# A change to a kernel

A Trainium2 kernel in Tile. Each change is traced through the code before it is run; then its result is given, and at the end why.

## The inputs

From the reference program:

~~~python
kernel_name = 'mk_conv_seq_d2_conv_nhwc96_6575f0'
~~~

The reference program's inputs, by name, type and shape:

~~~text
x: float32 [4, 128, 96, 96]
L0_conv_g_w: float32 [64, 128]
L0_conv_g_b: float32 [64]
L0_conv_theta_w: float32 [64, 128]
L0_conv_theta_b: float32 [64]
L0_conv_phi_w: float32 [64, 128]
L0_conv_phi_b: float32 [64]
L0_conv_W_w: float32 [128, 64]
L0_conv_W_b: float32 [128]
L0_conv_bn_gamma: float32 [128]
L0_conv_bn_beta: float32 [128]
L0_conv_bn_mean: float32 [128]
L0_conv_bn_var: float32 [128]
L1_conv_g_w: float32 [64, 128]
L1_conv_g_b: float32 [64]
L1_conv_theta_w: float32 [64, 128]
L1_conv_theta_b: float32 [64]
L1_conv_phi_w: float32 [64, 128]
L1_conv_phi_b: float32 [64]
L1_conv_W_w: float32 [128, 64]
L1_conv_W_b: float32 [128]
L1_conv_bn_gamma: float32 [128]
L1_conv_bn_beta: float32 [128]
L1_conv_bn_mean: float32 [128]
L1_conv_bn_var: float32 [128]
~~~

## The kernel

This version passes the check below. Parts that the changes do not touch are left out, as marked.

~~~python
from contextlib import ExitStack
import concourse.bass as bass
import concourse.tile as tile
from concourse import mybir
from concourse.bass import ts
from concourse.masks import make_identity
from concourse._compat import with_exitstack
F32 = mybir.dt.float32
I32 = mybir.dt.int32
AF = mybir.ActivationFunctionType
ALU = mybir.AluOpType
AX = mybir.AxisListType
PSUM = bass.MemoryType.PSUM
P = 128
B, C, CI, H, W = 4, 128, 64, 96, 96
HW = H * W
NK = (H // 2) * (W // 2)
QT = 512
NQ = HW // QT
KT = 128
NKT = NK // KT
GT = 6
CC = 4 * W
BN_EPS = 1e-5
PARAMS = ["g_w", "g_b", "theta_w", "theta_b", "phi_w", "phi_b", "W_w", "W_b",
          "bn_gamma", "bn_beta", "bn_mean", "bn_var"]
PT = 2 * QT
NP = HW // PT
KB = 2
NB = NKT // KB
FIRST = 7
NU = 4
UB = 3
UN = 4 * W
UK = UN // 4
TB = NKT // 2
STEPS = (8, 9, 11, 12, 14, 17, 20, 23)
THETAS = 6
CENTRED = (3, 6)
ALONE = (1, 10)
LOADS = (4, 12)
STORE = 3
DRAIN = 15
FOLDS = (8, 9, 11, 12, 15), (17, 18, 20, 21, 24)
LAST_FOLDS = (8, 9, 11, 12, 17)
HALVES = (11, 1)
KEPT = 13
TURN = 9
AHEAD = 14
NORM, PROJECT = (1, 11), (3, 13)
PREPARE = (1, 4, 10)
SQ = 32
EXPS = 5
WARM = (6, 3)
CYCLE = 2 * NB
ORDER = ((0, 0), (1, 0), (0, 1), (2, 0), (1, 1), (3, 0), (2, 1), (3, 1))
SHIFT = 35.0
SUM_MIN, SUM_MAX = 1e-20, 1e30
@with_exitstack
def shifted_blocks(ctx: ExitStack, tc: tile.TileContext, x: bass.AP, layers, out: bass.AP):
    nc = tc.nc
    const = ctx.enter_context(tc.tile_pool(name="const", bufs=1))
    prep = ctx.enter_context(tc.tile_pool(name="prep", bufs=1))
    xp = ctx.enter_context(tc.tile_pool(name="xp", bufs=3))
    kvp = ctx.enter_context(tc.tile_pool(name="kvp", bufs=2))
    work = ctx.enter_context(tc.tile_pool(name="work", bufs=2))
    rowp = ctx.enter_context(
        tc.tile_pool(name="rowp", bufs=2, space=bass.MemoryType.DRAM)
    )
    heldp = ctx.enter_context(
        tc.tile_pool(name="heldp", bufs=1, space=bass.MemoryType.DRAM)
    )
    ps_sc = ctx.enter_context(tc.tile_pool(name="ps_sc", bufs=2, space=PSUM))
    ps_av = ctx.enter_context(tc.tile_pool(name="ps_av", bufs=1, space=PSUM))
    ps_misc = ctx.enter_context(tc.tile_pool(name="ps_misc", bufs=2, space=PSUM))
# ... lines 76 to 78 left out
    kept = const.tile([P, UN], F32, name="kept")
    ident, first_rows, late_rows = (kept[:, ts(i, P)] for i in range(3))
    make_identity(nc, ident)
    eps = const.tile([P, 1], F32, name="eps")
    nc.vector.memset(eps, BN_EPS)
    flag = const.tile([1, 1], I32, name="flag")
    nshift = const.tile([P, 1], F32, name="nshift")
    nc.vector.memset(nshift, -SHIFT)
    ones = const.tile([P, CI], F32, name="ones")
    nc.vector.memset(ones, 1.0)
    notes = const.tile([P, len(ORDER) * NP, 2], F32, name="notes")
    nc.vector.memset(notes, 0.0)
    stage = const.tile([P, NK], F32, name="stage")
    pooled = const.tile([P, 2, UB * UK], F32, name="pooled")
    sums = [const.tile([P, 2, UN], F32, name=f"sums_{i}") for i in range(2)]
    parts = const.tile([P, SQ], F32, name="parts")
    nc.vector.memset(parts, 1.0)
    limits = const.tile([P, 2], F32, name="limits")
    for i, limit in enumerate((SUM_MAX, 1.0 / SUM_MIN)):
        nc.vector.memset(limits[:, i : i + 1], limit)
    def new_x(b):
        return xp.tile([C, HW], F32, tag="x", name=f"x_{b}")
    def load_part(b, xt, i, n):
        src = x[b].rearrange("c h w -> c (h w)")
        nc.sync.dma_start(out=xt[:, ts(i, HW // n)], in_=src[:, ts(i, HW // n)])
    def load_x(b, n=6):
        xt = new_x(b)
        for i in range(n):
            load_part(b, xt, i, n)
        return xt
    def as_row(src):
        return src.rearrange("(o c) -> o c", o=1)
    def transposed(src, rows, cols, name, ps=None):
        if ps is None:
            ps = ps_misc.tile([P, QT], F32, tag="misc", name=f"{name}_ps")
        nc.tensor.transpose(ps[:cols, :rows], src, ident[:rows, :rows])
        t = const.tile([cols, rows], F32, name=name)
        nc.vector.tensor_copy(t, ps[:cols, :rows])
        return t
    def turned(dst, src):
        squares = [(i, j) for i in range(src.shape[0] // SQ) for j in range(src.shape[1] // SQ)]
        def step(some):
            for i, j in some:
                nc.vector.transpose(dst[ts(j, SQ), ts(i, SQ)], src[ts(i, SQ), ts(j, SQ)])
        return [lambda n=n: step(squares[n : n + 4]) for n in range(0, len(squares), 4)]
    class Layer:
        def __init__(self, l, p):
            self.l, self.p, self.col = l, p, {}
        def load_gphi(self, engines):
            self.gphi_nat = prep.tile([2 * CI, C], F32, tag="gphi_nat", name=f"gphi_nat_{self.l}")
            for i, key in enumerate(("g", "phi")):
                engines[i].dma_start(out=self.gphi_nat[ts(i, CI), :], in_=self.p[f"{key}_w"])
        def load_theta(self, engine):
            self.theta_nat = prep.tile([CI, C], F32, tag="theta_nat", name=f"theta_nat_{self.l}")
            engine.dma_start(out=self.theta_nat, in_=self.p["theta_w"])
        def load_W(self, engine):
            self.W_nat = prep.tile([C, CI], F32, tag="W_nat", name=f"W_nat_{self.l}")
            engine.dma_start(out=self.W_nat, in_=self.p["W_w"])
            self.g_b = prep.tile([C, CI], F32, tag="g_b", name=f"g_b_{self.l}")
            engine.dma_start(out=self.g_b, in_=self.p["g_b"].partition_broadcast(C))
        def make_std(self):
            self.std = prep.tile([C, 1], F32, name=f"std_{self.l}")
            nc.scalar.activation(self.std, self.col["bn_var"], AF.Sqrt, bias=eps)
        def make_gphi(self):
            self.gphi = transposed(self.gphi_nat, 2 * CI, C, f"gphiT_{self.l}")
        def make_theta(self, ps=None):
            self.theta = transposed(self.theta_nat, CI, C, f"thetaT_{self.l}", ps=ps)
        def make_scale(self):
            nc.vector.reciprocal(self.inv, self.std)
            nc.vector.tensor_mul(self.inv, self.inv, self.col["bn_gamma"])
            nc.vector.tensor_scalar(self.W_bn, self.W_nat, self.inv, None, ALU.mult)
        def steps_gphi(self):
            self.gphi = const.tile([C, 2 * CI], F32, name=f"gphiT_{self.l}")
            return turned(self.gphi, self.gphi_nat)
        def steps_mixed(self):
            low, high = slice(0, CI), slice(CI, P)
            g, phi = slice(0, CI), slice(CI, 2 * CI)
            m = self.mixed = const.tile([P, 7, CI], F32, name=f"mixed_{self.l}")
            w, theta = self.gphi, self.theta
            sub, add = nc.vector.tensor_sub, nc.vector.tensor_add
            def crossed():
                nc.scalar.copy(m[low, 3, :], theta[high])
                nc.scalar.copy(m[high, 1:3, :], w[low].rearrange("p (i c) -> p i c", i=2))
                nc.scalar.copy(m[high, 5, :], theta[low])
            def lower():
                sub(m[low, 1, :], w[low, g], w[low, phi])
                sub(m[low, 2, :], w[low, g], m[low, 3, :])
                sub(m[low, 4, :], w[low, g], theta[low])
                sub(m[low, 6, :], m[low, 1, :], theta[low])
                add(m[low, 5, :], m[low, 6, :], m[low, 3, :])
                sub(m[high, 0, :], w[high, g], m[high, 1, :])
            def upper():
                for i in (1, 2):
                    sub(m[high, i, :], m[high, i, :], w[high, phi])
                sub(m[high, 3, :], w[high, g], w[high, phi])
                sub(m[high, 4, :], w[high, g], theta[high])
                sub(m[high, 5, :], m[high, 5, :], theta[high])
            def crossed_again():
                nc.scalar.copy(m[high, 6, :], m[low, 6, :])
                nc.scalar.copy(m[low, 0, :], m[high, 0, :])
            def last():
                add(m[high, 6, :], m[high, 6, :], w[high, phi])
            return [crossed, lower, upper, crossed_again, last]
        def steps_theta(self):
            self.theta = const.tile([C, CI], F32, name=f"thetaT_{self.l}")
            return turned(self.theta, self.theta_nat)
        def steps_W(self):
            self.W = const.tile([2 * CI, C], F32, name=f"WT_{self.l}")
            self.W_bn = prep.tile([C, CI], F32, tag="W_bn", name=f"W_bn_{self.l}")
            self.inv = prep.tile([C, 1], F32, name=f"inv_{self.l}")
            twice = lambda: nc.scalar.copy(self.W[CI:, :], self.W[:CI, :])
            return [self.make_scale] + turned(self.W[:CI, :], self.W_bn) + [twice, self.make_shift]
        def make_shift(self):
            nc.vector.tensor_mul(self.g_b, self.g_b, self.W_bn)
            through = prep.tile([C, 1], F32, name=f"through_{self.l}")
            nc.vector.tensor_reduce(through, self.g_b, AX.X, ALU.add)
            shift = const.tile([C, 1], F32, name=f"shift_{self.l}")
            nc.vector.tensor_sub(shift, self.col["W_b"], self.col["bn_mean"])
            nc.vector.scalar_tensor_tensor(
                shift, shift, self.inv, self.col["bn_beta"], op0=ALU.mult, op1=ALU.add
            )
            nc.vector.tensor_add(shift, shift, through)
            self.shift = shift
    def columns(wanted, name, engine, rows=None):
        rows_given = rows
        if rows is None:
            rows = prep.tile([SQ, C], F32, name=f"rows_{name}")
        nc.vector.memset(rows, 0.0)
        for i, (w, key) in enumerate(wanted):
            n = w.p[key].shape[0]
            if n < C and rows_given is None:
                engine.dma_start(
                    out=rows[i : i + 1, :].rearrange("o (h n) -> o h n", n=n),
                    in_=as_row(w.p[key]).unsqueeze(1).to_broadcast([1, C // n, n]),
                )
                continue
            for h in range(C // n):
                engine.dma_start(out=rows[i : i + 1, ts(h, n)], in_=as_row(w.p[key]))
        def make(between=None):
            cols = const.tile([C, SQ if between is None else len(wanted)], F32, name=f"cols_{name}")
            for step in turned(cols if between is None else between, rows):
                step()
            if between is not None:
                nc.vector.tensor_copy(cols, between[:, : len(wanted)])
            for i, (w, key) in enumerate(wanted):
                w.col[key] = cols[:, i : i + 1]
        return make
    def two_banks(name):
        return [ps_misc.tile([P, QT], F32, tag="misc", name=f"{name}_{i}") for i in range(2)]
    def crosswise(part, take):
        def half(step):
            for c in range(2):
                for i in range(2):
                    out, lhsT, rhs = part(i, ts(i ^ step, CI), c)
                    nc.tensor.matmul(out, lhsT=lhsT, rhs=rhs, start=step == 0, stop=step == 1)
        return (lambda: half(0)), (lambda: half(1)), take
    class Block:
        def __init__(self, xt, w, store, name):
            self.xt, self.w, self.store, self.name = xt, w, store, name
            self.whole, self.gphi = False, stage
        def begin_keys(self):
            name = self.name
            self.phi = kvp.tile([P, NK], F32, tag="phi", name=f"phi_{name}")
            self.gT = kvp.tile([P, NKT, CI], F32, tag="gT", name=f"gT_{name}")
            self.centre = kvp.tile([P, 1], F32, tag="centre", name=f"centre_{name}")
            if not self.whole:
                self.thetas = rowp.tile([P, HW // 2], F32, tag="thetas", name=f"thetas_{name}")
        def keys_of(self, k, c, h):
            if self.whole:
                return self.phi[ts(h, CI), ts(2 * k + c, CI)]
            plane = h if k < TB else 1 - h
            return self.planes()[ts(h, CI), plane, ts(2 * (k % TB) + c, CI)]
        def planes(self):
            return self.phi.rearrange("p (i n) -> p i n", i=2)
        def chunk(self, k, rows):
            first, height, left, width = ((0, 8, 0, 64), (8, 8, 0, 64), (0, 16, 64, 32))[k % 3]
            first += k // 3 * 16
            pixels = self.xt[rows, :].rearrange("p (h w) -> p h w", w=W)
            return pixels[:, first : first + height, left : left + width]
        def pool(self, k, ps):
            w = self.chunk(k, slice(0, CI)).shape[2] // 2
            nc.vector.tensor_reduce(
                self.gphi[:, ts(k, KT)].rearrange("p (h w) -> p h w", w=w),
                ps.rearrange("p (h a w b) -> p h w a b", a=2, b=2, w=w),
                AX.XY,
                ALU.max,
            )
        def products(self, k, ps, upper=True, lower=True):
            pixels = self.chunk(k, slice(0, P))
            n = pixels.shape[1] // 2
            some = slice(0 if upper else n, 2 * n if lower else n)
            cols = slice(0 if upper else QT // 2, QT if lower else QT // 2)
            for c in range(2):
                nc.tensor.matmul(
                    ps[ts(c, CI), cols], lhsT=self.w.gphi[:, ts(c, CI)],
                    rhs=pixels[:, some, :], start=True, stop=True,
                )
        def banks(self, j):
            if j % 2 == 0:
                return two_banks(f"gphi_ps_{self.name}_{j}")
            ps = ps_sc.tile([P, PT], F32, tag="sc", name=f"gphi_ps_{self.name}_{j}")
            return [ps[:, ts(i, QT)] for i in range(2)]
        def pooled(self, j):
            pss = self.banks(j)
            for step in (self.products, self.pool):
                for i in range(2):
                    step(j * KB + i, pss[i])
        def pooled_first(self):
            pss = self.banks(0) + self.banks(1)
            self.products(0, pss[0])
            self.products(2, pss[2], lower=False)
            self.pool(0, pss[0])
            self.products(1, pss[1])
            self.pool(1, pss[1])
            self.products(2, pss[2], upper=False)
            self.products(3, pss[3])
            return pss[2:]
        def chunks(self, j):
            pss = two_banks(f"gphi_ps_{self.name}_{j}")
            def part(i, rows, c):
                return (
                    pss[i][ts(c, CI), :], self.w.gphi[rows, ts(c, CI)],
                    self.chunk(j * KB + i, rows),
                )
            def take():
                for i in range(2):
                    self.pool(j * KB + i, pss[i])
            return crosswise(part, take)
        def centring(self, n):
            centre, gphi = self.centre, self.gphi
            nc.vector.tensor_reduce(centre[CI:, :], gphi[CI:, : n * KT], AX.X, ALU.add)
            nc.vector.tensor_scalar(
                centre[CI:, :], centre[CI:, :], -1.0 / (n * KT), None, ALU.mult
            )
        def centred(self, keys):
            nc.scalar.activation(
                self.phi[CI:, keys], self.gphi[CI:, keys], AF.Identity, bias=self.centre[CI:, :]
            )
        def copied(self, keys):
            nc.scalar.copy(self.phi[:CI, keys], self.phi[CI:, keys])
        def batch(self, j):
            self.centred(ts(j, KB * KT))
            self.copied(ts(j, KB * KT))
        def square(self, i, k):
            tiles = ts(i, GT)
            g = self.gphi[:CI, :].rearrange("p (t k) -> p t k", k=KT)
            for c in range(CI // 32):
                nc.vector.transpose(
                    self.gT[ts(k, 32), tiles, ts(c, 32)], g[ts(c, 32), tiles, ts(k, 32)]
                )
    class Unit:
        def __init__(self, blk, u):
            self.blk, self.u, self.name = blk, u, f"{blk.name}_{u}"
            self.s = stage.rearrange("p (i n) -> p i n", n=UN)
            self.opens = u % 2 == 0
            self.steps = (
                (self.shared, self.shared_sum), (self.second, self.second_sum),
                (self.third, self.third_sum), (self.fourth, self.fourth_sum),
                (self.fifth, self.fifth_sum), (self.sixth, self.sixth_sum),
                (self.seventh, self.seventh_sum), (self.eighth, self.eighth_sum),
            )
        def columns(self, j):
            return ts(UB * self.u + j, UN)
        def pixels(self, j, rows, u=None):
            halves = self.blk.xt[rows, :].rearrange("p (c n) -> p c n", c=2)
            return halves[:, :, ts(UB * (self.u if u is None else u) + j, UN)]
        def build(self):
            low, high = slice(0, CI), slice(CI, P)
            one, two = sums
            def load(dst, src):
                return lambda: nc.sync.dma_start(out=dst(), in_=src())
            def add(dst, src):
                return lambda: nc.gpsimd.dma_start(out=dst(), in_=src(), accum_op=ALU.add)
            def x(j, rows):
                return lambda: self.pixels(j, rows)
            def of(tile, rows):
                return lambda: tile[rows]
# ... lines 356 to 373 left out
        def both(self, *some):
            self.pss = two_banks(f"unit_ps_{self.name}")
            self.A, self.B = (ps[:, :UN] for ps in self.pss)
            for c in range(2):
                for bank, (lhsT, rhs) in zip(self.pss, some):
                    nc.tensor.matmul(
                        bank[ts(c, CI), :UN], lhsT=lhsT, rhs=rhs[:, c, :], start=True, stop=True
                    )
        def mixed(self, rows, i):
            return self.blk.w.mixed[rows, i, :]
        def shared(self):
            low, high = slice(0, CI), slice(CI, P)
            self.both(
                (self.mixed(low, 0), sums[1][low]), (self.mixed(high, 0), self.pixels(0, high))
            )
        def shared_sum(self):
            nc.scalar.copy(self.s[:, 5, :], self.B)
            nc.scalar.copy(kept, self.A)
        def second(self):
            low, high = slice(0, CI), slice(CI, P)
            self.both(
                (self.mixed(low, 1), self.pixels(1, low)), (self.mixed(high, 2), sums[1][high])
            )
            nc.scalar.copy(self.s[:, 4, :], self.A)
        def second_sum(self):
            nc.vector.tensor_add(self.s[:, 3, :], self.s[:, 4, :], self.B)
        def third(self):
            low, high = slice(0, CI), slice(CI, P)
            self.both(
                (self.blk.w.gphi[low, :CI], sums[0][low]), (self.mixed(high, 1), sums[0][high])
            )
            nc.scalar.copy(self.s[:, 1, :], self.A)
        def third_sum(self):
            first = self.s[:, 5, :] if self.opens else kept
            nc.vector.tensor_add(self.s[:, 5, :], first, self.A)
            nc.vector.tensor_sub(self.s[:, 2, :], self.s[:, 1, :], self.B)
            nc.vector.tensor_add(self.s[:, 3, :], self.s[:, 3, :], self.s[:, 2, :])
        def fourth(self):
            low, high = slice(0, CI), slice(CI, P)
            self.both(
                (self.mixed(low, 4), self.pixels(2, low)),
                (self.mixed(high, 4), self.pixels(2, high)),
            )
            nc.scalar.copy(self.s[:, 0, :], self.A)
        def fourth_sum(self):
            nc.vector.tensor_add(self.s[:, 1, :], self.s[:, 1, :], self.A)
            nc.vector.tensor_add(self.s[:, 5, :], self.s[:, 0, :], self.B)
        def fifth(self):
            low, high = slice(0, CI), slice(CI, P)
            self.both(
                (self.mixed(low, 2), sums[0][low]), (self.blk.w.gphi[high, CI:], sums[0][high])
            )
        def fifth_sum(self):
            nc.vector.tensor_sub(self.s[:, 1, :], self.s[:, 1, :], self.A)
            nc.vector.tensor_sub(self.s[:, 2, :], self.B, self.s[:, 2, :])
            nc.vector.tensor_sub(self.s[:, 0, :], self.s[:, 0, :], self.B)
            nc.vector.tensor_sub(self.s[:, 3, :], self.s[:, 2, :], self.s[:, 4, :])
        def sixth(self):
            low, high = slice(0, CI), slice(CI, P)
            self.both(
                (self.mixed(low, 3), sums[0][low]), (self.mixed(high, 3), self.pixels(1, high))
            )
        def sixth_sum(self):
            bias = self.blk.w.col["theta_b"]
            nc.vector.tensor_add(self.s[:, 2, :], self.s[:, 2, :], self.B)
            nc.vector.scalar_tensor_tensor(
                self.s[:, 3, :], self.A, bias, self.s[:, 1, :], op0=ALU.add, op1=ALU.subtract
            )
            nc.vector.tensor_sub(self.s[:, 4, :], self.s[:, 4, :], self.A)
            nc.vector.scalar_tensor_tensor(
                self.s[:, 5, :], self.s[:, 3, :], bias, self.s[:, 5, :],
                op0=ALU.subtract, op1=ALU.add,
            )
            self.put_theta(2, 3)
        def seventh(self):
            low, high = slice(0, CI), slice(CI, P)
            self.both((self.mixed(low, 5), sums[0][low]), (self.mixed(high, 5), sums[1][high]))
        def seventh_sum(self):
            bias = self.blk.w.col["theta_b"]
            for i, ps in ((1, self.B), (4, self.A)):
                nc.vector.scalar_tensor_tensor(
                    self.s[:, i, :], ps, bias, self.s[:, i, :], op0=ALU.add, op1=ALU.add
                )
            self.put_theta(0, 1)
        def eighth(self):
            low, high = slice(0, CI), slice(CI, P)
            self.both((self.mixed(low, 6), sums[0][low]), (self.mixed(high, 6), sums[0][high]))
        def eighth_sum(self):
            nc.vector.tensor_sub(self.s[:, 4, :], self.s[:, 4, :], self.A)
            nc.vector.tensor_sub(self.s[:, 0, :], self.s[:, 0, :], self.A)
            nc.vector.tensor_add(self.s[:, 0, :], self.s[:, 0, :], self.B)
            self.put_theta(1, 4)
        def put_theta(self, j, i):
            nc.sync.dma_start(out=self.blk.thetas[:, self.columns(j)], in_=self.s[:, i, :])
        def pool(self, side, j, i):
            nc.vector.tensor_reduce(
                pooled[:, side, ts(j, UK)].rearrange("p (h w) -> p h w", w=W // 2),
                self.s[:, i, :].rearrange("p (h a w b) -> p h w a b", a=2, b=2, w=W // 2),
                AX.XY,
                ALU.max,
            )
        def pools(self):
            return [
                (11, lambda: self.pool(0, 0, 5)), (13, lambda: self.pool(1, 0, 3)),
                (16, lambda: self.pool(1, 1, 3)), (18, lambda: self.pool(0, 1, 2)),
                (19, lambda: self.pool(0, 2, 5)), (23, lambda: self.pool(1, 2, 0)),
                (21, lambda: self.square(0)), (22, lambda: self.square(1)),
            ] + ([(23, self.centring), (26, self.spread)] if self.u == 0 else [(24, self.spread)])
        def centring(self):
            centre = self.blk.centre
            nc.vector.tensor_reduce(centre[:CI, :], pooled[:CI, 1, :], AX.X, ALU.add)
            nc.vector.tensor_scalar(
                centre[:CI, :], centre[:CI, :], -1.0 / (UB * UK), None, ALU.mult
            )
        def spread(self):
            src = pooled[:, 1, :].rearrange("p (b k) -> p b k", k=32)
            planes = self.blk.planes().rearrange("p i (t k) -> p i t k", k=KT)
            if self.u == 0:
                nc.scalar.copy(self.blk.centre[CI:, :], self.blk.centre[:CI, :])
            dst = planes[:, :, :, ts(self.u, 32)]
            nc.scalar.activation(dst[:, 0], src, AF.Identity, bias=self.blk.centre)
            for h in range(2):
                nc.scalar.copy(dst[ts(1 - h, CI), 1], dst[ts(h, CI), 0])
        def square(self, side):
            src = pooled[ts(side, CI), 0, :].rearrange("p (b k) -> p b k", k=32)
            for c in range(CI // 32):
                nc.vector.transpose(
                    self.blk.gT[ts(self.u, 32), ts(side, TB), ts(c, 32)], src[ts(c, 32)]
                )
    class Pair:
        def __init__(self, blk, p, number):
            self.blk, self.p, self.number = blk, p, number
            self.name = f"{blk.name}_{p}"
            self.es, self.avs = {}, None
        def runs(self, full):
            if self.blk.whole:
                return full[:, ts(self.p, PT)].rearrange("p (r n) -> p r n", r=2)
            return full.rearrange("p (r n) -> p r n", r=2)[:, :, ts(self.p, QT)]
        def theta(self, ps):
            for h in range(2):
                nc.tensor.matmul(
                    ps[ts(h, CI), :], lhsT=self.blk.w.theta,
                    rhs=self.runs(self.blk.xt)[:, h, :], start=True, stop=True,
                )
        def load_theta(self):
            self.th = work.tile([P, QT], F32, tag="theta", name=f"theta_{self.name}", bufs=3)
            nc.sync.dma_start(out=self.th, in_=self.blk.thetas[:, ts(self.p, QT)])
        def theta_alone(self):
            pss = two_banks(f"theta_ps_{self.name}")
            def make():
                for c in range(2):
                    for r in range(2):
                        nc.tensor.matmul(
                            pss[r][ts(c, CI), :], lhsT=self.blk.w.theta[ts(r, CI), :],
                            rhs=self.runs(self.blk.xt)[ts(r, CI), c, :],
                            start=True, stop=True,
                        )
            def take():
                self.take_theta(pss[0])
                nc.vector.tensor_add(self.th, self.th, pss[1])
            return make, take
        def take_theta(self, ps):
            self.th = work.tile([P, QT], F32, tag="theta", name=f"theta_{self.name}", bufs=3)
            nc.scalar.activation(self.th, ps, AF.Identity, bias=self.blk.w.col["theta_b"])
        def scores(self, k):
            ps = ps_sc.tile([P, PT], F32, tag="sc", name=f"sc_{self.name}_{k}")
# ... lines 540 to 546 left out
            if e is None:
                e = work.tile([P, PT], F32, tag="exp", name=f"exp_{self.name}_{k}", bufs=EXPS)
            nc.scalar.activation(e, ps, AF.Exp, bias=nshift)
            self.es[k] = e
        def add_up(self, k):
            e = self.es[k]
            if k == 1:
                self.sum = work.tile([P, PT], F32, tag="sum", name=f"sum_{self.name}")
                nc.vector.tensor_add(self.sum, self.es[0], e)
            elif k > 1:
                nc.vector.tensor_add(self.sum, self.sum, e)
        def values(self, k):
            if k == 0:
                self.av = ps_av.tile([P, PT], F32, tag="av", name=f"av_{self.name}")
# ... lines 561 to 568 left out
            if k == NKT - 1:
                self.halves = work.tile([P, PT], F32, tag="halves", name=f"halves_{self.name}")
                nc.scalar.copy(self.halves, self.av)
        def last_values(self, i, keys):
            if i == 0 and not self.avs:
                self.avs = two_banks(f"av_{self.name}")
            for k in keys:
                for h in range(2):
                    nc.tensor.matmul(
                        self.avs[i][ts(h, CI), : QT // 2], lhsT=self.blk.gT[:, k, :],
                        rhs=self.es[k][:, ts(2 * i + h, QT // 2)],
                        start=(k == 0), stop=(k == NKT - 1),
                    )
        def folds(self):
# ... lines 583 to 585 left out
            def cross():
                self.turned = work.tile(
                    [P, QT], F32, tag="turned", name=f"turned_{self.name}", bufs=1
                )
                nc.sync.dma_start(out=self.turned[low], in_=self.sum[high, :QT])
                nc.sync.dma_start(out=self.turned[high], in_=self.sum[low, QT:])
            def add():
                for h in range(2):
                    nc.gpsimd.dma_start(
                        out=self.turned[ts(h, CI)], in_=self.sum[ts(h, CI), ts(h, QT)],
                        accum_op=ALU.add,
                    )
            def cross_again():
                for i, j, k in quads:
                    nc.sync.dma_start(
                        out=folded()[ts(i, SQ)], in_=self.turned[ts(j, SQ), ts(k, n)]
                    )
            def add_again():
                for i, j, k in quads:
                    nc.gpsimd.dma_start(
                        out=folded()[ts(i, SQ)], in_=self.turned[ts(i, SQ), ts(k, n)],
                        accum_op=ALU.add,
                    )
            def turn():
# ... lines 610 to 614 left out
                both = work.tile([P, 2, SQ], F32, tag="both", name=f"both_{self.name}", bufs=1)
# ... lines 616 to 618 left out
                if self.number == late:
                    self.rc = work.tile([P, PT], F32, tag="sum", name=f"rc_{self.name}")[:, :QT]
                else:
                    self.rc = self.halves[:, QT:]
                row = rowp.tile([2, QT], F32, tag="row", name=f"row_{self.name}")
                for i in range(P // SQ):
# ... lines 625 to 636 left out
        def turn(self, h):
            if h == 0:
                self.turned = work.tile(
                    [P, QT], F32, tag="turned", name=f"turned_{self.name}", bufs=1
                )
            nc.vector.transpose(self.turned, self.sum[:, ts(h, QT)])
            nc.vector.tensor_reduce(
                parts[:, ts(h, QT // SQ)],
                self.turned.rearrange("p (b k) -> p b k", k=SQ), AX.X, ALU.add,
            )
        def invert(self):
            four = late_rows[:SQ, :].rearrange("p (k q) -> p k q", q=SQ)
            both = work.tile([P, 2, SQ], F32, tag="both", name=f"both_{self.name}", bufs=1)[:SQ]
# ... lines 650 to 656 left out
            self.halves = work.tile([P, PT], F32, tag="halves", name=f"halves_{self.name}")
            self.y, self.rc = (self.halves[:, ts(i, QT)] for i in range(2))
            row = rowp.tile([2, QT], F32, tag="row", name=f"row_{self.name}")
            nc.sync.dma_start(
                out=row.rearrange("h (b k) -> (h b) k", k=SQ), in_=both[:, 1, :]
            )
            for h in range(2):
                nc.sync.dma_start(
                    out=self.rc[ts(h, CI), :].rearrange("p (r n) -> p r n", r=2),
                    in_=row[:, ts(h, QT // 2)].unsqueeze(0).to_broadcast([CI, 2, QT // 2]),
                )
        def add_halves(self):
            self.y = self.halves[:, :QT]
            if self.number < late:
                nc.gpsimd.dma_start(out=self.y, in_=self.halves[:, QT:], accum_op=ALU.add)
            else:
                nc.vector.tensor_add(self.y, self.y, self.halves[:, QT:])
        def normalise(self):
            nc.vector.tensor_mul(self.y, self.y, self.rc)
        def multiply(self):
            if self.number < late:
                self.pss = two_banks(f"W_ps_{self.name}")
            else:
                ps = ps_sc.tile([P, PT], F32, tag="sc", name=f"W_ps_{self.name}")
                self.ps, self.pss = ps, [ps[:, ts(h, QT)] for h in range(2)]
            for c in range(2):
                for h in range(2):
                    nc.tensor.matmul(
                        self.pss[h][ts(c, CI), :], lhsT=self.blk.w.W[ts(h, CI), ts(c, CI)],
                        rhs=self.y[ts(h, CI), :], start=True, stop=True,
                    )
        def add(self):
            here = self.runs(self.blk.xt)
            if self.number < late:
                for h in range(2):
                    nc.scalar.activation(
                        self.halves[:, ts(h, QT)], self.pss[h], AF.Identity,
                        bias=self.blk.w.shift,
                    )
                nc.gpsimd.dma_start(
                    out=here, in_=self.halves.rearrange("p (r n) -> p r n", r=2),
                    accum_op=ALU.add,
                )
            else:
                for h in range(2):
                    dst = here[:, h, :]
                    nc.vector.scalar_tensor_tensor(
                        dst, self.pss[h], self.blk.w.shift, dst, op0=ALU.add, op1=ALU.add
                    )
                self.put()
        def put(self):
            if self.blk.store is not None:
                parts = [slice(0, 2)] if self.number < late - 5 else [slice(0, 1), slice(1, 2)]
                there, here = self.runs(self.blk.store), self.runs(self.blk.xt)
                for r in parts:
                    nc.sync.dma_start(out=there[:, r, :], in_=here[:, r, :])
        def scale(self, i):
            some = ts(i, QT // 2)
            nc.vector.tensor_mul(self.y[:, some], self.avs[i][:, : QT // 2], self.rc[:, some])
        def multiply_half(self, i, ps):
            n = QT // 2
            for c in range(2):
                for h in range(2):
                    nc.tensor.matmul(
                        ps[ts(c, CI), h * QT : h * QT + n],
                        lhsT=self.blk.w.W[ts(h, CI), ts(c, CI)],
                        rhs=self.y[ts(h, CI), ts(i, n)], start=True, stop=True,
                    )
            return ps.rearrange("p (r n) -> p r n", r=2)[:, :, :n]
        def add_half(self, i, ps):
            here, there = (self.runs(t)[:, i, :] for t in (self.blk.xt, self.blk.store))
            halves = here.rearrange("p (r n) -> p r n", r=2)
            nc.vector.scalar_tensor_tensor(
                halves, ps, self.blk.w.shift, halves, op0=ALU.add, op1=ALU.add
            )
            nc.sync.dma_start(out=there, in_=here)
    def thetas(both):
        pss = two_banks(f"theta_ps_{both[0].name}")
        def part(i, rows, c):
            pair = both[i]
            return (
                pss[i][ts(c, CI), :], pair.blk.w.theta[rows, :],
                pair.runs(pair.blk.xt[rows, :])[:, c, :],
            )
        def take():
            for i in range(2):
                both[i].take_theta(pss[i])
        return crosswise(part, take)
    ws = [Layer(l, p) for l, p in enumerate(layers)]
    ws[0].load_gphi((nc.scalar, nc.sync))
    xs = {0: load_x(0, 12)}
    ws[0].load_theta(nc.scalar)
    first_cols = columns(
        [(ws[0], "theta_b"), (ws[0], "bn_var"), (ws[1], "bn_var")], "first", nc.scalar,
        first_rows[:SQ, :],
    )
    nc.scalar.preload_act_table(AF.Sqrt)
    rest = ("bn_gamma", "bn_beta", "bn_mean", "W_b")
    other_cols = columns(
# ... lines 756 to 759 left out
    for b, l in ORDER:
        store = out[b].rearrange("c h w -> c (h w)") if l else None
        blocks.append(Block(None, ws[l], store, f"{b}_{l}"))
    def set_x(n):
        blocks[n].xt = xs[ORDER[n][0]]
    def begin(n):
        blocks[n].begin_keys()
    pairs = [Pair(blk, p, n * NP + p) for n, blk in enumerate(blocks) for p in range(NP)]
    total = len(pairs) * NB
    warm = ps_av.tile([P, PT], F32, tag="av", name="warm_ps")
    idle = nc.const_aps.tensor(1.0, (P, P), F32)
    def busy(n):
        for i in range(n):
            nc.tensor.matmul(warm[:, :P], lhsT=idle, rhs=idle, start=True, stop=True)
    set_x(0)
    blocks[0].whole = True
    begin(0)
    b0 = blocks[0]
    busy(WARM[0])
    ws[0].make_gphi()
    busy(WARM[1])
    for step in ws[0].steps_theta():
        step()
    first_cols(late_rows[:, :SQ])
    second_batch = b0.pooled_first()
    b0.centring(KB)
    b0.batch(0)
    for j in range(1, FIRST):
        if j == 1:
            for i in range(KB):
                b0.pool(KB + i, second_batch[i])
        else:
            b0.pooled(j)
        if j == 3:
            th = ps_sc.tile([P, PT], F32, tag="sc", name="theta_ps_0")[:, :QT]
            pairs[0].theta(th)
            pairs[0].take_theta(th)
        if j >= GT // KB:
            b0.square(0, j - GT // KB)
        if j < FIRST - 1:
            b0.batch(j)
        if j == 1:
            for w in ws:
                w.make_std()
            nc.scalar.preload_act_table(AF.Exp)
    xs[1] = load_x(1)
    after = {8: [other_cols]}
    for i, step in enumerate(ws[0].steps_mixed()):
        after[3 + i] = after.get(3 + i, []) + [step]
    for i, step in enumerate(ws[0].steps_W()):
        after[(10, 11, 12, 13, 17)[i]] = [step]
    after[9] = [lambda: ws[1].load_gphi((nc.sync, nc.sync)), lambda: ws[1].load_theta(nc.sync)]
    after[17] += [lambda: ws[1].load_W(nc.sync)]
    steps = [lambda i=i: late_steps("gphi", i) for i in range(4)]
    steps += [lambda i=i: late_steps("theta", i) for i in range(2)]
    steps += [lambda i=i: late_steps("mixed", i) for i in range(5)]
    steps += [lambda i=i: late_steps("W", i) for i in range(5)]
    made = {}
    def late_steps(what, i):
        if i == 0:
            made[what] = getattr(ws[1], f"steps_{what}")()
        made[what][i]()
    for i, step in enumerate(steps):
        after[CYCLE + i // len(PREPARE) * CYCLE + PREPARE[i % len(PREPARE)]] = [step]
    keys = {4 * j: (0, FIRST + j) for j in range(NB - FIRST)}
    squares = {k: [(1, k)] for k in range(4)} | {5: [(2, k) for k in range(4)]}
    stages, tails = {}, {}
    def later(t, step):
        tails.setdefault(t, []).append(step)
    for n in range(1, len(blocks)):
        first = (n - 1) * NP * NB // CYCLE * CYCLE
        later(first, lambda n=n: set_x(n))
        later(first + STEPS[3], lambda n=n: begin(n))
        for u in range(NU):
            unit, cycle = Unit(blocks[n], u), first + u * CYCLE
            for i, t in enumerate(STEPS):
                if i == 0 and not unit.opens:
                    continue
                assert cycle + t not in stages
                stages[cycle + t] = (unit, i)
            for i, step in unit.build() + unit.pools():
                later(cycle + i, step)
    loads = {
        2 * CYCLE + 7 + i // 2 * CYCLE + i % 2 * 7: (2, i) for i in range(6)
    } | {
        14 * CYCLE + 14 + (i + 1) // 2 * CYCLE - i % 2 * 7: (3, i) for i in range(6)
    }
    late = len(pairs) - 2
    base, spares = total - CYCLE, []
    def kept_exp(number, k):
        first, stop = {late - 1: (KEPT, NKT), late: (0, KEPT), late + 1: (0, NKT)}.get(
            number, (0, 0)
        )
        if not first <= k < stop:
            return None
        if not spares:
            spares.extend(new_x(f"spare_{i}") for i in range(2))
        n = HW // PT
        return spares[k // n][:, ts(k % n, PT)]
    valued = {t: [divmod(2 * (t - 1) + i, NKT) for i in range(KB)] for t in range(1, total)}
    valued |= {base - 3 + i: [(late - 1, KEPT - 3 + i)] for i in range(3)}
    valued |= {
# ... lines 862 to 867 left out
    for t in range(total):
        q, s = 2 * (t // CYCLE), t % CYCLE
        even, odd = pairs[q : q + 2]
        first, second, take = None, *pending
        pending = (None, None)
        unit, stage_of = stages.get(t, (None, None))
        assert unit is None or (t not in keys and second is None)
        if t in keys:
            n, i = keys[t]
            if t == 0:
                second, *held = blocks[n].chunks(i)
            else:
                first, *pending = blocks[n].chunks(i)
        elif t == 2:
            second, take = held
        elif unit:
            first, take = unit.steps[stage_of]
        elif t == THETAS:
            first, *pending = thetas(pairs[1:3])
        elif 0 < q < NP - 1 and s in ALONE:
            second, take = pairs[q + 1 + ALONE.index(s)].theta_alone()
        elif gone and s in PROJECT:
            pair = gone[PROJECT.index(s)]
            second, take = pair.multiply, pair.add
            later(t + STORE, pair.put)
        now, j = divmod(t, NB)
        if s == 0 and q:
            gone = pairs[q - 2 : q]
        if s == 0:
            for pair, at in zip((even, odd), FOLDS) if q < late else [(even, LAST_FOLDS)]:
                for i, step in zip(at, pair.folds()):
                    later(t + i, step)
        for i, at in enumerate(LOADS):
            if s == at and NP - 1 <= q < len(pairs) - 1 - i:
                pairs[q + 1 + i].load_theta()
        if q == late and s == DRAIN:
            nc.gpsimd.drain()
        if t in loads:
# ... lines 906 to 908 left out
            load_part(b, xs[b], i, 6)
        for i in range(KB):
            pairs[now].scores(j * KB + i)
            if i == 0 and first:
                first()
        if second:
            second()
        for i in range(KB):
            pairs[now].add_up(j * KB + i)
            if i == 0 and take:
                take()
        if t == 1:
            b0.batch(FIRST - 1)
        if t in CENTRED:
            b0.batch(FIRST + CENTRED.index(t))
        for n, k in valued.get(t, []):
            pairs[n].values(k)
        for i, pair in enumerate(gone):
            if s == NORM[i]:
                pair.normalise()
        for i, pair in enumerate((even, gone[1] if gone else None)):
            if pair and s == HALVES[i] and pair.number < late:
                pair.add_halves()
        for i, k in squares.get(t, []):
            b0.square(i, k)
        for step in tails.pop(t, []):
            step()
        for step in after.pop(t, []):
            step()
    assert not after and not tails
    def check():
        good = const.tile([P, 2], F32, name="good")
        nc.vector.tensor_reduce(good, notes.rearrange("p n w -> p w n"), AX.X, ALU.add)
        nc.vector.tensor_tensor(good, good, limits, op=ALU.is_le)
        nc.vector.tensor_reduce(parts[:, :1], good, AX.X, ALU.add)
        four = late_rows[:SQ, :].rearrange("p (k q) -> p k q", q=SQ)
        for k in range(P // SQ):
            nc.vector.transpose(four[:, k, :], parts[ts(k, SQ), :])
        nc.vector.tensor_reduce(good[:1, :1], late_rows[:1, :], AX.X, ALU.add)
        nc.vector.tensor_scalar(flag, good[:1, :1], 2 * P - 0.5, None, ALU.is_lt)
    even, odd = pairs[late:]
    for h in range(2):
        odd.turn(h)
    odd.invert()
    even.add_halves()
    even.normalise()
    check()
    odd.last_values(0, range(NKT))
    odd.last_values(1, range(TURN))
    even.multiply()
    odd.last_values(1, range(TURN, AHEAD))
    even.add()
    banks = [
        pool.tile([P, PT], F32, tag=tag, name=f"W_ps_{odd.name}_{i}")
        for i, (pool, tag) in enumerate(((ps_av, "av"), (ps_sc, "sc")))
    ]
    bad = nc.values_load(flag[0:1, 0:1])
    with tc.If(bad > 0) as found:
        general_blocks(
            tc, x, layers, out, heldp, spares, stage, sums, banks + [even.ps],
            [odd.avs[0], even.pss[1]],
        )
    with found.Else():
        odd.last_values(1, range(AHEAD, NKT))
        odd.scale(0)
        first = odd.multiply_half(0, banks[0])
        odd.scale(1)
        second = odd.multiply_half(1, banks[1])
        odd.add_half(0, first)
        odd.add_half(1, second)
def general_blocks(tc: tile.TileContext, x: bass.AP, layers, out: bass.AP, heldp, images_on_chip,
                   stage, sums, wide, narrow):
    nc = tc.nc
    n_blocks = 2 * B
    image, more = images_on_chip
    keys, phi, e, eT = (more[:, ts(i, NK)] for i in range(4))
    phi = phi[:CI, :]
    eT = eT.rearrange("p (k q) -> p k q", q=P)
    used = [0]
    def take(src, *shape):
        n = 1
        for m in shape[1:]:
            n *= m
        used[0] += n
        return src[: shape[0], used[0] - n : used[0]]
    gT = take(stage, P, NKT * CI).rearrange("p (k c) -> p k c", c=CI)
    ident, xt, th, y = (take(stage, n, P) for n in (P, P, CI, CI))
    part = take(stage, C, CC)
    best = take(stage, P, CC // 4)
    cols, tops, eps, inv, shift, top, total = (
        take(stage, P, n) for n in (7, len(wide), 1, 1, 1, 1, 1)
    )
    used[0] = 0
    flat = sums[0].rearrange("p i n -> p (i n)")
    nats = [take(flat, P, C) for _ in range(2)]
    W_nat = take(flat, C, CI)
    used[0] = 0
    flat = sums[1].rearrange("p i n -> p (i n)")
    squares = [take(flat, P, P) for _ in range(3)]
    make_identity(nc, ident)
    nc.gpsimd.memset(eps, BN_EPS)
    def copy(dst, src):
        nc.gpsimd.dma_start(out=dst, in_=src)
    images = heldp.tile([B, C, HW], F32, name="images")
    copy(images, x.rearrange("b c h w -> b c (h w)"))
    n_rows = (P, P, CI, 7)
    at = [sum(n_rows[:i]) for i in range(len(n_rows) + 1)]
    weights = heldp.tile([n_blocks, at[-1], C], F32, name="weights")
    others = heldp.tile([n_blocks, at[-1], C], F32, name="others")
    waiting = heldp.tile([B, C, HW], F32, name="waiting")
    def rows(some, i, j=0, n=None):
        n = n_rows[i] - j if n is None else n
        return weights[some, at[i] + j : at[i] + j + n, :]
    for l, p in enumerate(layers):
        some = slice(l * B, (l + 1) * B)
        def keep(dst, src):
            copy(dst, src.unsqueeze(0).to_broadcast([B, *src.shape]))
        for h, key in enumerate(("g", "phi")):
            keep(rows(some, 0, h * CI, CI), p[f"{key}_w"])
            keep(rows(some, 3, 0, 1)[:, :, ts(h, CI)], p[f"{key}_b"].unsqueeze(0))
            keep(rows(some, 1, h * CI, CI), p["theta_w"])
            keep(rows(some, 3, 1, 1)[:, :, ts(h, CI)], p["theta_b"].unsqueeze(0))
        keep(rows(some, 2), p["W_w"].rearrange("(r a) i -> r (a i)", a=2))
        for i, key in enumerate(("W_b", "bn_gamma", "bn_beta", "bn_mean", "bn_var")):
            keep(rows(some, 3, 2 + i, 1), p[key].unsqueeze(0))
    def turned(src, nrows, ncols, dst):
        ps = narrow[0]
        nc.tensor.transpose(ps[:ncols, :nrows], src, ident[:nrows, :nrows])
        nc.scalar.copy(dst[:ncols, :nrows], ps[:ncols, :nrows])
        return dst[:ncols, :nrows]
    first = slice(0, 1)
    with tc.For_i(0, n_blocks, 1):
        copy(cols, rows(first, 3).rearrange("n r c -> c (n r)"))
        gphi_b, theta_b, W_b, gamma, beta, mean, var = (cols[:, i : i + 1] for i in range(7))
        two = []
        for i, nat in enumerate(nats):
            copy(nat, rows(first, i).rearrange("n r c -> (n r) c"))
            two.append(turned(nat, P, C, squares[i]))
        gphi, theta = two
        copy(W_nat, rows(first, 2).rearrange("n r (a i) -> (n r a) i", a=2))
        nc.scalar.activation(inv, var, AF.Sqrt, bias=eps)
        nc.vector.reciprocal(inv, inv)
        nc.vector.tensor_mul(inv, inv, gamma)
        nc.vector.tensor_sub(shift, W_b, mean)
        nc.vector.scalar_tensor_tensor(shift, shift, inv, beta, op0=ALU.mult, op1=ALU.add)
        nc.vector.tensor_scalar(W_nat, W_nat, inv, None, ALU.mult)
        WT = turned(W_nat, C, CI, squares[2])
        copy(image, images[0])
        with tc.For_i(0, HW // CC, 1) as r:
            nc.scalar.copy(part, image[:, bass.ds(r * CC, CC)])
            ps = narrow[0]
            nc.tensor.matmul(ps[:, :CC], lhsT=gphi, rhs=part, start=True, stop=True)
            nc.vector.tensor_reduce(
                best.rearrange("p (h w) -> p h w", w=W // 2),
                ps[:, :CC].rearrange("p (h a w b) -> p h w a b", a=2, b=2, w=W // 2),
                AX.XY, ALU.max,
            )
            nc.scalar.activation(
                keys[:, bass.ds(r * (CC // 4), CC // 4)], best, AF.Identity, bias=gphi_b
            )
        copy(phi, keys[CI:, :])
# ... lines 1070 to 1073 left out
        with tc.For_i(0, HW // P, 1) as i:
            nc.scalar.copy(xt, image[:, bass.ds(i * P, P)])
            ps = narrow[0]
            nc.tensor.matmul(ps[:, :P], lhsT=theta, rhs=xt, start=True, stop=True)
            nc.scalar.activation(th, ps[:CI, :P], AF.Identity, bias=theta_b[:CI])
            pieces = [(k, min(PT, NK - k)) for k in range(0, NK, PT)]
            for j, ((at_key, n), sc) in enumerate(zip(pieces, wide)):
                for k in range(0, n, QT):
                    some = slice(k, min(k + QT, n))
                    nc.tensor.matmul(
                        sc[:, some], lhsT=th, rhs=phi[:, at_key + some.start : at_key + some.stop],
                        start=True, stop=True,
                    )
                nc.vector.tensor_reduce(tops[:, j : j + 1], sc[:, :n], AX.X, ALU.max)
            nc.vector.tensor_reduce(top, tops, AX.X, ALU.max, negate=True)
            for (at_key, n), sc in zip(pieces, wide):
                nc.scalar.activation(e[:, at_key : at_key + n], sc[:, :n], AF.Exp, bias=top)
# ... lines 1091 to 1116 left out
    copy(out.rearrange("b c h w -> b c (h w)"), images)
def nonlocal_blocks(tc: tile.TileContext, x: bass.AP, layers, out: bass.AP):
    shifted_blocks(tc, x, layers, out)
_INS = ["x"] + [f"L{l}_conv_{p}" for l in range(2) for p in PARAMS]
_OUTS = [((B, C, H, W), "float32")]
def kernel(**inputs):
# ... lines 1123 to 1129 left out
    for name in _INS:
        a = _np.ascontiguousarray(inputs[name])
        arrays[f"in_{name}_dram"] = a
        args[name] = nc.dram_tensor(f"in_{name}_dram", a.shape, _mybir.dt.from_np(a.dtype), kind="ExternalInput").ap()
    outs = []
    for i, (shape, dtype) in enumerate(_OUTS):
        dt = _mybir.dt.from_np(_np.dtype(dtype))
        outs.append(nc.dram_tensor(f"out_{i}_dram", shape, dt, kind="ExternalOutput").ap())
    layers = [{p: args[f"L{l}_conv_{p}"] for p in PARAMS} for l in range(2)]
# ... lines 1139 to 1144 left out
~~~

## The check

Each version is built for the chip and then run in the instruction-level simulator with its race detector on. The run must end, and the outputs must be finite and agree with the reference within bounds. A version can fail by a data race, a semaphore race, a deadlock, NaN or inf, wrong values, a read of memory that it has not written, or a refusal by the build. The simulator fills memory that was never written with NaN and refuses most reads of bytes that still belong to an earlier tile. Tile gives a tile its slot at its first write; tiles of one tag take their slots in the order in which the code first writes them, while other ready work may be reordered; a deadlock over slots is found when the kernel is built. The race detector takes semaphore waits and drains, with what follows from them, as order. Queue order serves between TensorE's matmuls and transposes, except in the row-tile case below; on another engine it does not order a compute instruction's write after an earlier compute instruction's read, whatever the distance. It also counts as data races, when nothing orders them, two engines on one PSUM bank and 32-partition quadrant, reads included; two matmuls from different row tiles of one tiling mode into one bank and quadrant; and two Pool instructions in which different Q7 cores both read or both write the same 16 partitions, the cores being counted from each operand's start partition. A wait on an engine's compute instruction covers its earlier compute instructions. Most reads of SBUF or PSUM bytes last written under another tensor's name are refused, padding included.

## Change 1, to the kernel above

~~~diff
--- before.py
+++ after.py
@@ -713,22 +713,30 @@
         def scale(self, i):
             some = ts(i, QT // 2)
             nc.vector.tensor_mul(self.y[:, some], self.avs[i][:, : QT // 2], self.rc[:, some])
-        def multiply_half(self, i, ps):
+        def multiply_half(self, i, places, alone=None):
             n = QT // 2
             for c in range(2):
                 for h in range(2):
                     nc.tensor.matmul(
-                        ps[ts(c, CI), h * QT : h * QT + n],
+                        places[h][ts(c, CI), :],
                         lhsT=self.blk.w.W[ts(h, CI), ts(c, CI)],
-                        rhs=self.y[ts(h, CI), ts(i, n)], start=True, stop=True,
-                    )
-            return ps.rearrange("p (r n) -> p r n", r=2)[:, :, :n]
-        def add_half(self, i, ps):
+                        rhs=self.y[ts(h, CI), ts(i, n)], start=True, stop=h != alone,
+                    )
+        def add_half(self, i, ps, halves):
+            here = self.runs(self.blk.xt)[:, i, :].rearrange("p (r n) -> p r n", r=2)[:, halves]
+            nc.vector.scalar_tensor_tensor(
+                here, ps, self.blk.w.shift, here, op0=ALU.add, op1=ALU.add
+            )
+        def add_last(self, ps):
+            here = self.runs(self.blk.xt)[:, 1, QT // 2 :]
+            for c in range(2):
+                nc.tensor.matmul(
+                    ps[ts(c, CI), :], lhsT=eye[ts(c, CI), :], rhs=here[ts(c, CI), :],
+                    start=False, stop=True,
+                )
+            nc.scalar.activation(here, ps, AF.Identity, bias=self.blk.w.shift)
+        def put_half(self, i):
             here, there = (self.runs(t)[:, i, :] for t in (self.blk.xt, self.blk.store))
-            halves = here.rearrange("p (r n) -> p r n", r=2)
-            nc.vector.scalar_tensor_tensor(
-                halves, ps, self.blk.w.shift, halves, op0=ALU.add, op1=ALU.add
-            )
             nc.sync.dma_start(out=there, in_=here)
     def thetas(both):
         pss = two_banks(f"theta_ps_{both[0].name}")
@@ -821,6 +829,11 @@
         made[what][i]()
     for i, step in enumerate(steps):
         after[CYCLE + i // len(PREPARE) * CYCLE + PREPARE[i % len(PREPARE)]] = [step]
+    eye = prep.tile([2 * CI, C], F32, tag="gphi_nat", name="eye")[:, :CI]
+    def make_eye():
+        for h in range(2):
+            make_identity(nc, eye[ts(h, CI), :])
+    after[max(after) + 1] = [make_eye]
     keys = {4 * j: (0, FIRST + j) for j in range(NB - FIRST)}
     squares = {k: [(1, k)] for k in range(4)} | {5: [(2, k) for k in range(4)]}
     stages, tails = {}, {}
@@ -960,22 +973,27 @@
     even.add()
     banks = [
         pool.tile([P, PT], F32, tag=tag, name=f"W_ps_{odd.name}_{i}")
-        for i, (pool, tag) in enumerate(((ps_av, "av"), (ps_sc, "sc")))
+        for i, (pool, tag) in enumerate(((ps_av, "av"), (ps_sc, "sc"), (ps_sc, "sc")))
     ]
+    first = banks[0].rearrange("p (r n) -> p r n", r=2)[:, :, : QT // 2]
+    second = [ps[:, : QT // 2] for ps in banks[1:]]
     bad = nc.values_load(flag[0:1, 0:1])
     with tc.If(bad > 0) as found:
         general_blocks(
-            tc, x, layers, out, heldp, spares, stage, sums, banks + [even.ps],
-            [odd.avs[0], even.pss[1]],
+            tc, x, layers, out, heldp, spares, stage, sums, banks,
+            [odd.avs[0], banks[2][:, QT:]],
         )
     with found.Else():
         odd.last_values(1, range(AHEAD, NKT))
         odd.scale(0)
-        first = odd.multiply_half(0, banks[0])
+        odd.multiply_half(0, [first[:, h, :] for h in range(2)])
         odd.scale(1)
-        second = odd.multiply_half(1, banks[1])
-        odd.add_half(0, first)
-        odd.add_half(1, second)
+        odd.multiply_half(1, second, 1)
+        odd.add_last(second[1])
+        odd.add_half(0, first, slice(0, 2))
+        odd.put_half(0)
+        odd.add_half(1, second[0].unsqueeze(1), slice(0, 1))
+        odd.put_half(1)
 def general_blocks(tc: tile.TileContext, x: bass.AP, layers, out: bass.AP, heldp, images_on_chip,
                    stage, sums, wide, narrow):
     nc = tc.nc
~~~

### Trace

1. The diff in order.
 - `multiply_half(i, places, alone=None)`: output goes to `places[h][ts(c, CI), :]`, and `stop=h != alone`.
 - `add_half(i, ps, halves)`: the DVE add now covers chosen halves, and the store moves to `put_half`.
 - `add_last(ps)`: two new matmuls with `eye` as lhsT, `start=False`, then a ScalarE Identity into xt.
 - `eye`: a `[128, 128]` tile of pool `prep`, tag `gphi_nat`, sliced to 64 columns. It is filled by `make_eye` at `after[max(after) + 1]`.
 - `banks`: three tiles (av, sc, sc). `first` is a two-bank view of `banks[0]`, and `second` is the first 256 columns of `banks[1]` and `banks[2]`.
 - `general_blocks` receives `banks` and `banks[2][:, QT:]` in place of `even.ps` and `even.pss[1]`.
 - The Else branch has a new order of calls.

2. `multiply_half` shapes. n = 256. For i=0, `first` is `banks[0]` viewed `[P, 2, 256]`, so `first[:, h, :]` is columns 0:256 (bank 0) or 512:768 (bank 1). These are the old places `h * QT : h * QT + n`. For i=1, h=0 goes to `banks[1][:, :256]` and h=1 to `banks[2][:, :256]`. Each output is 64 × 256 fp32, 1 KiB, inside one bank. The call order with c outer is (c0,h0), (c0,h1), (c1,h0), (c1,h1). Row tile h always writes the places of h, so within this method no bank sees two row tiles. Closed.

3. `stop`: with `alone=1`, h=0 gives `0 != 1` True and h=1 gives False. With `alone=None` both are True. So only `second[1]` stays open, and its start=True matmuls for c=0 and c=1 lie in quadrants 0-1 and 2-3. Neither clears the other's bits. Closed by the quadrant granularity of the zero region.

4. Values of the split add. Old `add_half(1)` paired half r=h of `here` with the output of h. The new code gives half 0 `second[0].unsqueeze(1)`, shape [P,1,256], against `[:, 0:1]`, also [P,1,256]. Half 1 is columns 256:512 of run 1, which is `here = self.runs(self.blk.xt)[:, 1, QT // 2 :]`. `add_last` computes y·W + I·x, then adds `shift`. For c, lhsT = `eye[64c:64c+64, :]`, a 64×64 identity, and rhs = x of channels 64c to 64c+63, landing on partitions 64c. The channels agree. Values are right if accumulation is orderly.

5. Who writes `eye`? `steps` has 4+2+5+5 = 16 entries. NB = 9, CYCLE = 18. The last key is 18 + 5·18 + 1 = 109, so `make_eye` runs at t = 110, far below `total` = 64·9 = 576. The previous `gphi_nat` tile is layer 1's, read by `steps_gphi`, whose four steps are at i = 0..3 (t = 19, 22, 28, 37). No later reader of `gphi_nat` is printed: `steps_mixed` reads `w.gphi`. So the slot frees and no cycle forms. Both 64-row parts are written before the Else reads them. The second identity starts at partition 64. Could Q7 cores clash? Any Pool instructions inside one `make_identity` on one slice share the start partition, so the core mapping is the same, and the other half is on other partitions. Closed within `make_eye`.

6. Slots of tag `sc`, bufs=2. `even.ps` is a `sc` tile because `even.number` equals `late`. Its readers are the two DVE adds of `even.add()`, issued before the branch. The next first writes are of `banks[1]` and `banks[2]`. With two slots, one of them must take the slot of `even.ps`, whose last reader is now before the branch since `general_blocks` no longer uses it. No circular wait appears.

7. `general_blocks` views. Pieces of NK = 2304 are 1024, 1024 and 256, so `wide[2]` uses columns 0:256 of `banks[2]`, and `narrow[1]` is columns 512:1024, the other bank. No overlap. Parts of that function are left out (before and after the Exp), so their use of `narrow[1]` is unseen, but the shape `[P, 512]` is that of `even.pss[1]`.

8. Operand legality in `add_last`. lhsT and rhs both start at partition 64c in SBUF, output at PSUM partition 64c. For c=0 the tile is rows 0-63, columns 0-63. For c=1 it is rows 64-127, columns 64-127. ScalarE reads PSUM and writes fp32 SBUF. All legal. The activation overwrites `here`, which the matmuls read, but it also reads their output, so it waits on them.

9. Row tiles on the open bank. Who writes bank 0 of `banks[2]`, quadrants 0-1?
 - `multiply_half(1, second, 1)`, (c=0, h=1): `lhsT=self.blk.w.W[ts(1, CI), ts(0, CI)]`, `rhs=self.y[ts(1, CI), ...]`: SBUF partitions 64-127, so row tile 64, output partitions 0-63.
 - `add_last`, c=0: `lhsT=eye[ts(0, CI), :]`, `rhs=here[ts(0, CI), :]`: row tile 0, output `ps[ts(0, CI), :]`, partitions 0-63 of the same bank.
 Both use 64×64 tiles. For c=1 both are row tile 64, so queue order serves there.

10. Does anything order the c=0 pair? The issue sequence is (c0,h1), (c1,h0), (c1,h1), then `add_last` c0. The last reads `eye` (Pool, t = 110) and `here`, whose last writers are x's loads and the previous layer's add, all long past. Neither waits on an instruction that itself waited for (c0,h1). The PSUM dependency is between two TensorE instructions, which get queue order only. The Trainium skill page on PSUM says that different row tiles may not use one bank at once, that software must synchronise them, and that two such writes into one bank and quadrant raise the collision or give silently wrong sums. The `start=False` flag adds no semaphore.

11. Does the existing `crosswise` show a cover? It also changes row tile on a bank (`ts(i ^ step, CI)`), but `half(1)` is issued as a `second` in the next t, or at t = 2 for the first one. Score matmuls in between take `sc` slots, which wait on ScalarE Exp reads of earlier scores. Those waits can pass on completion of the first half. In `add_last` no such matmul with a wait stands between, so that cover is absent.

12. Remaining accesses. `add_half(0, first, ...)` reads `banks[0]` by DVE while ScalarE reads `banks[2]`: different banks. `add_half(1)` reads `banks[1]`. `put_half(1)` reads both the DVE and the ScalarE half, with dependencies tracked. Closed.

13. Weighing. The eye tile, the slots, shapes and values all hold. The c=0 matmul of `add_last` against (c=0, h=1) of `multiply_half` is a pair across row tiles in one bank and quadrants 0-1 without a semaphore, on every schedule in which Else runs, the normal path. The forecast is a data race of the PSUM bank kind.

Verdict before the run: it fails with a data race (chance of passing: 9 in 100).

### Result

The version failed with a data race.

~~~text
PsumBankConflict: PSUM bank conflict (core 0): PE WRITE(W_ps_3_1_8_2_21886) and the earlier PE WRITE(W_ps_3_1_8_2_21886) both use PSUM bank 0, partitions 0-31, and nothing orders them: the earlier instruction is PE instruction #11588 and engine PE is only synchronized with PE instructions through #11582. PSUM collision: two Tensor Engine matmuls from different row tiles (stationary operands at SBUF partitions 64 and 0, tiling mode 64x64) write the same PSUM bank quadrant (partitions 0-63 and 0-63) without ordering. The PE array runs different row tiles of one tiling mode concurrently; on trn2 this is NRT error 1004 (PSUM_COLLISION) at 4 or more fp32 columns per matmul and silently wrong sums at 1-2 columns.
Prior Instruction I-22083 :  PE Matmult out=[dt.float32@W_ps_3_1_8_2_21886_set:[[1024, 64], [1, 256]]] in=[dt.float32@halves_3_1_8_21792_set+65792:[[1024, 64], [1, 256]], dt.float32@WT_1_3222_set+8192:[[128, 64], [1, 64]]] start_tensor_calc=True stop_tensor_calc=False tile_size=(64, 64) tile_position=(64, 0) 
Current Instruction I-22086 :  PE Matmult wait:S[Pool_49]>=4 out=[dt.float32@W_ps_3_1_8_2_21886_set:[[1024, 64], [1, 256]]] in=[dt.float32@x_3_9441_set+8960:[[9216, 64], [1, 256]], dt.float32@eye_277_set:[[128, 64], [1, 64]]] start_tensor_calc=False stop_tensor_calc=True tile_size=(64, 64) tile_position=(0, 0)  update:S[PE_49]++1
~~~

## Trying a fix

Steps 9 and 10 found this: I-22083 is `multiply_half`'s (c=0, h=1) matmul at tile position (64, 0), and I-22086 is `add_last`'s c=0 matmul at (0, 0). Both write `W_ps_3_1_8_2`; the latter's wait, `Pool_49`, does not cover PE instruction #11588.

~~~diff
--- before.py
+++ after.py
@@ -730,9 +730,5 @@
         def add_last(self, ps):
             here = self.runs(self.blk.xt)[:, 1, QT // 2 :]
-            for c in range(2):
-                nc.tensor.matmul(
-                    ps[ts(c, CI), :], lhsT=eye[ts(c, CI), :], rhs=here[ts(c, CI), :],
-                    start=False, stop=True,
-                )
+            nc.tensor.matmul(ps, lhsT=eye, rhs=here, start=False, stop=True)
             nc.scalar.activation(here, ps, AF.Identity, bias=self.blk.w.shift)
         def put_half(self, i):
@@ -830,8 +826,7 @@
     for i, step in enumerate(steps):
         after[CYCLE + i // len(PREPARE) * CYCLE + PREPARE[i % len(PREPARE)]] = [step]
-    eye = prep.tile([2 * CI, C], F32, tag="gphi_nat", name="eye")[:, :CI]
+    eye = prep.tile([2 * CI, C], F32, tag="gphi_nat", name="eye")
     def make_eye():
-        for h in range(2):
-            make_identity(nc, eye[ts(h, CI), :])
+        make_identity(nc, eye)
     after[max(after) + 1] = [make_eye]
     keys = {4 * j: (0, FIRST + j) for j in range(NB - FIRST)}
~~~

One 128 by 128 identity matmul adds x to all 128 partitions of `second[1]`. It spans every row, so it is no second row tile of the 64x64 mode, and queue order should serve. The `eye` tile already holds 128 columns, so space is unchanged. The risks are that the detector also refuses a change of tiling mode inside an open group, or that a later fault was hidden. Both look small. Chance of passing: 83 in 100.

The patched version passed the check.

The run confirms that the 64x64-mode conflict is gone and that the outputs agree with the reference; the patched version was not run on a chip. The patch cures the fault: the x term now uses all 128 rows, so it is no row tile of that mode, and the accumulation stays on the Tensor engine. It gives up only the split into c halves. The whole-tile `make_identity` was not tested alone.

## Why change 1 failed

The Trainium skill's PSUM page gives the rule, as the message does: two matmuls from different row tiles of one tiling mode may not write one PSUM bank and quadrant unless software orders them.

Before the change, `multiply_half` gave each h its own bank, and `add_half` added x on the Vector engine, so these two methods put no two row tiles on one bank.

A chip would be harmed: the page reports error 1004 for such writes at 4 or more fp32 columns, and these have 256. This pair was not run on one.

The trace in hindsight. The trace's forecast was right, and by the right cause. Step 9 decided it by naming the pair, and step 10 by finding no covering wait.

Step 5 is false in "`total` = 64·9 = 576": NP = 9 and there are 8 blocks, so there are 72 pairs, and 72·9 = 648. The conclusion that t = 110 is reached still holds.

The Pool remark in step 5 rests on the unprinted `make_identity`. Step 7 rests partly on left-out lines of `general_blocks`, and step 11 on those of `scores`.

The failing version was built and ran into the Else branch, so its new slots do not deadlock. The pass of the patched version bears out the values of the split add with an x term accumulated by the Tensor engine. It does not settle the Pool remark, since the patch fills `eye` with one call.

To carry over. When a matmul is added that writes a PSUM bank and quadrant which another matmul also writes, compare the start partitions of the two stationary operands and their tiling modes. If the row tiles of one mode differ, look for a wait or an explicit drain that covers the earlier write, because neither queue order nor `start=False` orders such a pair.
